# Attention stage: a scratch tile and periodic GpSimd memsets between the indirect row gathers

A Trainium2 kernel in raw Bass, reviewed for correctness before it was run.

## The reference

~~~python
import numpy as np
import jax
import jax.numpy as jnp
def _softmax(x, axis=-1):
    return jax.nn.softmax(x, axis=axis)
def _gelu(x):
    return jax.nn.gelu(x, approximate=True)
def _silu(x):
    return jax.nn.silu(x)
def _sigmoid(x):
    return jax.nn.sigmoid(x)
def _layernorm(x, axis=-1, eps=1e-05):
    m = jnp.mean(x, axis=axis, keepdims=True)
    v = jnp.var(x, axis=axis, keepdims=True)
    return (x - m) / jnp.sqrt(v + eps)
def _scatter_add(tgt, idx, src, axis=0):
    return tgt.at[idx].add(src)
def _segment_sum(src, seg, n):
    return jax.ops.segment_sum(src, seg, n)
kernel_name = 'mk_gnn_resnorm_d4_gnn_r32_61b624'
def setup_inputs(seed: int=0):
    np.random.seed(seed)
    _w = jnp.asarray
    def _rec_inputs():
        import jax
        import jax.numpy as jnp
        _gk = jax.random.key(seed)
        x = -0.000202 + 1 * jax.random.normal(jax.random.fold_in(_gk, 1), (3125, 64), jnp.float32)
        src = jax.random.randint(jax.random.fold_in(_gk, 2), (100000,), 0, 3125, jnp.int32)
        dst = jax.random.randint(jax.random.fold_in(_gk, 3), (100000,), 0, 3125, jnp.int32)
        _o = jnp.argsort(dst, stable=True)
        src = src[_o]
        dst = dst[_o]
        edge_attr_64 = 0.000189758 + 1.00013 * jax.random.normal(jax.random.fold_in(_gk, 13), (100000, 64), jnp.float32)
        edge_type_8 = jax.random.randint(jax.random.fold_in(_gk, 15), (100000,), 0, 8, jnp.int32)
        return (x, src, dst, edge_attr_64, edge_type_8)
    x, src, dst, edge_attr_64, edge_type_8 = _rec_inputs()
    def _L0_gnn_setup():
        import jax, jax.numpy as jnp
        import numpy as np
        NEG_SLOPE = 0.2
        def _gat_relation(x, src, dst, mask, N, Wr, a_src, a_dst, br):
            h = x @ Wr
            s = h @ a_src
            d = h @ a_dst
            e = jax.nn.leaky_relu(s[src] + d[dst], negative_slope=NEG_SLOPE)
            e = jnp.where(mask, e, -jnp.inf)
            m = jax.ops.segment_max(e, dst, num_segments=N)
            w = jnp.where(mask, jnp.exp(e - m[dst]), 0.0)
            denom = jax.ops.segment_sum(w, dst, num_segments=N)
            alpha = w / denom[dst]
            msg = alpha[:, None] * h[src]
            return jax.ops.segment_sum(msg, dst, num_segments=N) + br
        key = jax.random.key(seed)
        ks = jax.random.split(key, 9)
        N, E, D, F, R = (3125, 50000, 64, 64, 8)
        x = jax.random.normal(ks[0], (N, D), dtype=jnp.float32)
        edge_index = jax.random.randint(ks[1], (2, E), 0, N, dtype=jnp.int32)
        edge_type = jax.random.randint(ks[2], (E,), 0, R, dtype=jnp.int32)
        W_self = jax.random.normal(ks[3], (D, F), dtype=jnp.float32) * 0.1
        b_self = jax.random.normal(ks[4], (F,), dtype=jnp.float32) * 0.1
        W = jax.random.normal(ks[5], (R, D, F), dtype=jnp.float32) * 0.1
        att_src = jax.random.normal(ks[6], (R, F), dtype=jnp.float32) * 0.1
        att_dst = jax.random.normal(ks[7], (R, F), dtype=jnp.float32) * 0.1
        bias = jax.random.normal(ks[8], (R, F), dtype=jnp.float32) * 0.1
        return {'x': x, 'edge_index': edge_index, 'edge_type': edge_type, 'W_self': W_self, 'b_self': b_self, 'W': W, 'att_src': att_src, 'att_dst': att_dst, 'bias': bias}
    _L0_gnn_all = _L0_gnn_setup()
    _L0_gnn_in = {k: v for k, v in _L0_gnn_all.items() if k in ('W_self', 'b_self', 'W', 'att_src', 'att_dst', 'bias')}
    del _L0_gnn_all
    def _L1_gnn_setup():
        import jax, jax.numpy as jnp
        import numpy as np
        N_NODES = 3125
        N_EDGES = 50000
        D_IN = 64
        D_OUT = 64
        key = jax.random.key(seed)
        k1, k2, k3, k4, k5 = jax.random.split(key, 5)
        feat = jax.random.normal(k1, (N_NODES, D_IN), dtype=jnp.float32)
        weight1 = jax.random.normal(k2, (D_IN, D_OUT), dtype=jnp.float32) * (1.0 / np.sqrt(D_IN))
        weight2 = jax.random.normal(k3, (D_IN, D_OUT), dtype=jnp.float32) * (1.0 / np.sqrt(D_IN))
        src = jax.random.randint(k4, (N_EDGES,), 0, N_NODES, dtype=jnp.int32)
        dst = jax.random.randint(k5, (N_EDGES,), 0, N_NODES, dtype=jnp.int32)
        return {'feat': feat, 'weight1': weight1, 'weight2': weight2, 'src': src, 'dst': dst}
    _L1_gnn_all = _L1_gnn_setup()
    _L1_gnn_in = {k: v for k, v in _L1_gnn_all.items() if k in ('weight1', 'weight2')}
    del _L1_gnn_all
    def _L2_gnn_setup():
        import jax, jax.numpy as jnp
        import numpy as np
        N_NODES = 50000
        N_EDGES = 25000
        D = 64
        N_LAYERS = 3
        key = jax.random.key(seed)
        ks = jax.random.split(key, 5)
        x = jax.random.normal(ks[0], (N_NODES, D), dtype=jnp.float32)
        edge_index = jax.random.randint(ks[1], (2, N_EDGES), 0, N_NODES, dtype=jnp.int64)
        scale = 1.0 / np.sqrt(D)
        W_msg = jax.random.normal(ks[2], (N_LAYERS, D, D), dtype=jnp.float32) * scale
        W_self = jax.random.normal(ks[3], (N_LAYERS, D, D), dtype=jnp.float32) * scale
        b = jax.random.normal(ks[4], (N_LAYERS, D), dtype=jnp.float32) * 0.01
        return {'x': x, 'edge_index': edge_index, 'W_msg': W_msg, 'W_self': W_self, 'b': b}
    _L2_gnn_all = _L2_gnn_setup()
    _L2_gnn_in = {k: v for k, v in _L2_gnn_all.items() if k in ('W_msg', 'W_self', 'b')}
    del _L2_gnn_all
    def _L3_gnn_setup():
        import jax, jax.numpy as jnp
        import numpy as np
        N_NODES = 50000
        N_EDGES = 25000
        D_NODE = 64
        D_EDGE = 64
        D_H = 128
        D_U = 32
        D_OUT = 64
        N_GRAPHS = 16
        key = jax.random.key(seed)
        ks = jax.random.split(key, 16)
        x = jax.random.normal(ks[0], (N_NODES, D_NODE), dtype=jnp.float32)
        edge_index = jax.random.randint(ks[1], (2, N_EDGES), 0, N_NODES, dtype=jnp.int64)
        edge_attr = jax.random.normal(ks[2], (N_EDGES, D_EDGE), dtype=jnp.float32)
        u = jax.random.normal(ks[3], (N_GRAPHS, D_U), dtype=jnp.float32)
        batch = jnp.sort(jax.random.randint(ks[4], (N_NODES,), 0, N_GRAPHS, dtype=jnp.int64))
        s = 0.05
        W1 = jax.random.normal(ks[5], (D_H, D_NODE + D_EDGE), dtype=jnp.float32) * s
        b1 = jax.random.normal(ks[6], (D_H,), dtype=jnp.float32) * s
        W2 = jax.random.normal(ks[7], (D_H, D_H), dtype=jnp.float32) * s
        b2 = jax.random.normal(ks[8], (D_H,), dtype=jnp.float32) * s
        Wa = jax.random.normal(ks[9], (D_H, D_NODE + D_H + D_U), dtype=jnp.float32) * s
        ba = jax.random.normal(ks[10], (D_H,), dtype=jnp.float32) * s
        Wb = jax.random.normal(ks[11], (D_OUT, D_H), dtype=jnp.float32) * s
        bb = jax.random.normal(ks[12], (D_OUT,), dtype=jnp.float32) * s
        return {'x': x, 'edge_index': edge_index, 'edge_attr': edge_attr, 'u': u, 'batch': batch, 'W1': W1, 'b1': b1, 'W2': W2, 'b2': b2, 'Wa': Wa, 'ba': ba, 'Wb': Wb, 'bb': bb}
    _L3_gnn_all = _L3_gnn_setup()
    _L3_gnn_in = {k: v for k, v in _L3_gnn_all.items() if k in ('u', 'W1', 'b1', 'W2', 'b2', 'Wa', 'ba', 'Wb', 'bb')}
    del _L3_gnn_all
    return {'x': x, 'src': src, 'dst': dst, 'edge_attr_64': edge_attr_64, 'edge_type_8': edge_type_8, 'L0_gnn_W_self': _L0_gnn_in['W_self'], 'L0_gnn_b_self': _L0_gnn_in['b_self'], 'L0_gnn_W': _L0_gnn_in['W'], 'L0_gnn_att_src': _L0_gnn_in['att_src'], 'L0_gnn_att_dst': _L0_gnn_in['att_dst'], 'L0_gnn_bias': _L0_gnn_in['bias'], 'L1_gnn_weight1': _L1_gnn_in['weight1'], 'L1_gnn_weight2': _L1_gnn_in['weight2'], 'L2_gnn_W_msg': _L2_gnn_in['W_msg'], 'L2_gnn_W_self': _L2_gnn_in['W_self'], 'L2_gnn_b': _L2_gnn_in['b'], 'L3_gnn_u': _L3_gnn_in['u'], 'L3_gnn_W1': _L3_gnn_in['W1'], 'L3_gnn_b1': _L3_gnn_in['b1'], 'L3_gnn_W2': _L3_gnn_in['W2'], 'L3_gnn_b2': _L3_gnn_in['b2'], 'L3_gnn_Wa': _L3_gnn_in['Wa'], 'L3_gnn_ba': _L3_gnn_in['ba'], 'L3_gnn_Wb': _L3_gnn_in['Wb'], 'L3_gnn_bb': _L3_gnn_in['bb']}
def reference(x, src, dst, edge_attr_64, edge_type_8, L0_gnn_W_self, L0_gnn_b_self, L0_gnn_W, L0_gnn_att_src, L0_gnn_att_dst, L0_gnn_bias, L1_gnn_weight1, L1_gnn_weight2, L2_gnn_W_msg, L2_gnn_W_self, L2_gnn_b, L3_gnn_u, L3_gnn_W1, L3_gnn_b1, L3_gnn_W2, L3_gnn_b2, L3_gnn_Wa, L3_gnn_ba, L3_gnn_Wb, L3_gnn_bb):
    import jax
    import jax.numpy as jnp
    def _L0_gnn_ref(x, edge_index, edge_type, W_self, b_self, W, att_src, att_dst, bias):
        import jax, jax.numpy as jnp
        import numpy as np
        NEG_SLOPE = 0.2
        def _gat_relation(x, src, dst, mask, N, Wr, a_src, a_dst, br):
            h = x @ Wr
            s = h @ a_src
            d = h @ a_dst
            e = jax.nn.leaky_relu(s[src] + d[dst], negative_slope=NEG_SLOPE)
            e = jnp.where(mask, e, -jnp.inf)
            m = jax.ops.segment_max(e, dst, num_segments=N)
            w = jnp.where(mask, jnp.exp(e - m[dst]), 0.0)
            denom = jax.ops.segment_sum(w, dst, num_segments=N)
            alpha = w / denom[dst]
            msg = alpha[:, None] * h[src]
            return jax.ops.segment_sum(msg, dst, num_segments=N) + br
        N = x.shape[0]
        R = W.shape[0]
        loops = jnp.arange(N, dtype=edge_index.dtype)
        src = jnp.concatenate([edge_index[0], loops])
        dst = jnp.concatenate([edge_index[1], loops])
        ones_loops = jnp.ones((N,), dtype=bool)
        out = x @ W_self + b_self
        for r in range(R):
            mask = jnp.concatenate([edge_type == r, ones_loops])
            out = out + _gat_relation(x, src, dst, mask, N, W[r], att_src[r], att_dst[r], bias[r])
        return out
    def _L1_gnn_ref(feat, weight1, weight2, src, dst):
        import jax, jax.numpy as jnp
        import numpy as np
        N_NODES = 3125
        N_EDGES = 50000
        D_IN = 64
        D_OUT = 64
        N = feat.shape[0]
        ones_e = jnp.ones(src.shape[0], dtype=feat.dtype)
        out_deg = jnp.clip(jax.ops.segment_sum(ones_e, src, num_segments=N), 1.0)
        feat_n = feat * jax.lax.rsqrt(out_deg)[:, None]
        h_src = feat_n[src]
        copy_sum = jax.ops.segment_sum(h_src, dst, num_segments=N)
        inner_sum = jax.ops.segment_sum(h_src * feat_n[dst], dst, num_segments=N)
        rst = copy_sum @ weight1 + inner_sum @ weight2
        in_deg = jnp.clip(jax.ops.segment_sum(ones_e, dst, num_segments=N), 1.0)
        rst = rst * jax.lax.rsqrt(in_deg)[:, None]
        return rst
    def _L2_gnn_ref(x, edge_index, W_msg, W_self, b):
        import jax, jax.numpy as jnp
        import numpy as np
        N_NODES = 50000
        N_EDGES = 25000
        D = 64
        N_LAYERS = 3
        n = x.shape[0]
        src, dst = (edge_index[0], edge_index[1])
        n_layers = W_msg.shape[0]
        for i in range(n_layers):
            msg = x[src] @ W_msg[i]
            agg = jax.ops.segment_sum(msg, dst, num_segments=n)
            x = x @ W_self[i] + agg + b[i]
            if i < n_layers - 1:
                x = jax.nn.relu(x)
        return x
    def _L3_gnn_ref(x, edge_index, edge_attr, u, batch, W1, b1, W2, b2, Wa, ba, Wb, bb):
        import jax, jax.numpy as jnp
        import numpy as np
        N_NODES = 50000
        N_EDGES = 25000
        D_NODE = 64
        D_EDGE = 64
        D_H = 128
        D_U = 32
        D_OUT = 64
        N_GRAPHS = 16
        row, col = (edge_index[0], edge_index[1])
        h = jnp.concatenate([x[col], edge_attr], axis=1)
        h = jax.nn.relu(h @ W1.T + b1)
        h = jax.nn.relu(h @ W2.T + b2)
        n = x.shape[0]
        summed = jax.ops.segment_sum(h, row, num_segments=n)
        cnt = jax.ops.segment_sum(jnp.ones((h.shape[0],), dtype=h.dtype), row, num_segments=n)
        agg = summed / jnp.maximum(cnt, 1.0)[:, None]
        z = jnp.concatenate([x, agg, u[batch]], axis=1)
        z = jax.nn.relu(z @ Wa.T + ba)
        return z @ Wb.T + bb
    edge_index = jnp.stack([src, dst])
    batch0 = jnp.zeros((3125,), jnp.int32)
    x = _layernorm(x + _L0_gnn_ref(x, edge_index, edge_type_8, L0_gnn_W_self, L0_gnn_b_self, L0_gnn_W, L0_gnn_att_src, L0_gnn_att_dst, L0_gnn_bias), axis=-1)
    x = _layernorm(x + _L1_gnn_ref(x, L1_gnn_weight1, L1_gnn_weight2, src, dst), axis=-1)
    x = _layernorm(x + _L2_gnn_ref(x, edge_index, L2_gnn_W_msg, L2_gnn_W_self, L2_gnn_b), axis=-1)
    x = _layernorm(x + _L3_gnn_ref(x, edge_index, edge_attr_64, L3_gnn_u, batch0, L3_gnn_W1, L3_gnn_b1, L3_gnn_W2, L3_gnn_b2, L3_gnn_Wa, L3_gnn_ba, L3_gnn_Wb, L3_gnn_bb), axis=-1)
    return x
_drawn_inputs = setup_inputs
def setup_inputs(seed=0):
    import zlib
    import numpy as np
    out = dict(_drawn_inputs(seed))
    spreads = {}
    factors = {'edge_attr_64': 8.0,
     'L0_gnn_att_dst': 19.931,
     'L2_gnn_b': 45.351,
     'L3_gnn_b1': 8.0,
     'L3_gnn_W2': 3.07,
     'L3_gnn_b2': 8.0,
     'L3_gnn_ba': 2.878}
    for name, (base, spread) in spreads.items():
        noise = np.random.default_rng([zlib.crc32(name.encode()), seed]).standard_normal(out[name].shape)
        drawn = base * np.exp(spread * noise) if base else spread * noise
        out[name] = jnp.asarray(drawn.astype(out[name].dtype))
    for name, factor in factors.items():
        out[name] = (out[name] * factor).astype(out[name].dtype)
    return out
~~~

## The kernel before

This version passed the check below.

Parts that the change does not touch are left out, as marked.

~~~python
from contextlib import ExitStack
import concourse.bass as bass
from concourse import mybir
from concourse.alu_op_type import AluOpType as ALU
ACT = mybir.ActivationFunctionType
AX = mybir.AxisListType.X
F32 = mybir.dt.float32
BF16 = mybir.dt.bfloat16
F16 = mybir.dt.float16
I32 = mybir.dt.int32
U32 = mybir.dt.uint32
P = 128
N = 3125
E = 100000
D = 64
R = 8
H = 128
DU = 32
NT = -(-N // P)
NP = NT * P
PAD_NODE = -(-N // 16) * 16
EC = -(-E // P)
EP = EC * P
GN = P // R
NG = PAD_NODE // GN + 1
GW = 208
B = 8
NB0 = -(-((E + (NG - 1) * (P - 1)) // P + -(-(EP - E) // P)) // (2 * B)) * 2
NB3 = -(-(EC + NT + 1) // (2 * B)) * 2
NV = P * B
CR = (EP + P) // (20 * P) * P
MW = 7
RW = MW + D
TW = D + 2
SPARE = NP
NACC = 4
BIG = float(2.0 ** 100)
SLOPE = 0.2
EPS = 1e-5
CW = 512
DC = -(-NP // CW)
RING = 6
AW = NT * GN
SW = AW + NT
SLOTS = NB0 * B + 1
PG = NP // GN
CG = CW // GN
HELD = 4
AHEAD = 1
FIRST_TILES = 12
LEAD = 3
ZW = (NP + P) // 8
# ... lines 53 to 62 left out
class Stage(ExitStack):
# ... lines 64 to 70 left out
    def semaphore(self, name):
        self.sems.append(self.nc.alloc_semaphore(name=name))
        return self.sems[-1]
def constants(nc, k):
    with Stage(nc) as c:
        const_step = c.semaphore("const_step")
# ... lines 77 to 116 left out
def edge_keys(nc, k):
    with Stage(nc) as c:
        def sb(name, shape, dt=F32):
            return c.enter_context(nc.sbuf_tensor(name, shape, dt))
        def sem(name):
            return c.semaphore(name)
# ... lines 123 to 141 left out
        hist = c.enter_context(nc.psum_tensor("hist", [P, P], F32))
        folded = c.enter_context(nc.psum_tensor("folded", [P, 512], F32))
# ... lines 144 to 173 left out
        h_ps = c.enter_context(nc.psum_tensor("h_ps", [P, 2, CW], F32))
        s_ps = c.enter_context(nc.psum_tensor("s_ps", [P, 2, CW], F32))
        w_ps = c.enter_context(nc.psum_tensor("w_ps", [P, CW], F32))
# ... lines 177 to 382 left out
def node_tables(nc, k):
    with Stage(nc) as c:
        def sb(name, shape, dt=F32):
            return c.enter_context(nc.sbuf_tensor(name, shape, dt))
        def sem(name):
            return c.semaphore(name)
# ... lines 389 to 397 left out
        v_ps = c.enter_context(nc.psum_tensor("v_ps", [P, 4, CW], F32))
# ... lines 399 to 452 left out
def group_records(nc, k):
    with Stage(nc) as c:
        def sb(name, shape, dt=F32):
            return c.enter_context(nc.sbuf_tensor(f"gr_{name}", shape, dt))
        def sem(name):
            return c.semaphore(f"gr_{name}")
        iota_group = sb("iota_group", [P, GW])
        below = sb("below", [P, P], BF16)
        ones = sb("ones", [P, P], BF16)
        next_place = sb("next_place", [P, GW])
        hot = sb("hot", [P, GW], BF16)
        places = sb("places", [P, GW])
        scrap = sb("scrap", [P, GW])
        place = sb("place", [P, 1])
        place_i = sb("place_i", [P, 1], U32)
        rec = sb("rec", [P, RW])
        before = c.enter_context(nc.psum_tensor("gr_before", [P, CW], F32))
        column = c.enter_context(nc.psum_tensor("gr_column", [P, CW], F32))
        copied, masks_ready, step_sem, hot_ready = sem("copied"), sem("masks_ready"), sem("step"), sem("hot_ready")
        counted, place_ready, loaded, placed = sem("counted"), sem("place_ready"), sem("loaded"), sem("placed")
        passed, skipped, tail_copied = sem("passed"), sem("skipped"), sem("tail_copied")
        block = c.enter_context(nc.Block())
        def disorder(engine):
            return nc.values_load_multi_w_load_instructions(
                k.unsorted_i[0:1, 0:1], engines=[engine], min_val=0, max_val=EP,
                skip_runtime_bounds_check_because="a number of edges")[1][0]
        @block.sync
        def _(sp):
            with sp.If(disorder(mybir.EngineType.SP) > 0):
                sp.dma_start(k.meta_copy, k.meta[0:EP, :]).then_inc(copied, 16)
                sp.dma_start(k.attr[EP:EP + P, :], k.edge_attr[EP:EP + P, :]).then_inc(tail_copied, 16)
                sp.wait_ge(tail_copied, 16)
                sp.wait_ge(copied, 16)
                meta = k.meta_copy.rearrange("(p j) c -> p (j c)", p=P)
                features = k.edge_attr[0:EP, :].rearrange("(p j) c -> p (j c)", p=P)
                sp.dma_start(rec[:, 0:MW], meta[:, 0:MW]).then_inc(loaded, 16)
                sp.dma_start(rec[:, MW:RW], features[:, 0:D]).then_inc(loaded, 16)
                with sp.Fori(1, EC) as j:
                    sp.wait_ge(placed, j * 32)
                    sp.dma_start(rec[:, 0:MW], meta[:, bass.ds(j * MW, MW)]).then_inc(loaded, 16)
                    sp.dma_start(rec[:, MW:RW], features[:, bass.ds(j * D, D)]).then_inc(loaded, 16)
            with sp.Else():
                sp.sem_inc(skipped, 1)
        @block.gpsimd
        def _(pool):
            with pool.If(disorder(mybir.EngineType.Pool) > 0):
                nc.gpsimd.iota(iota_group[:], [[1, GW]], base=0, channel_multiplier=0,
                               allow_small_or_imprecise_dtypes=True).then_inc(masks_ready, 1)
                nc.gpsimd.tensor_copy(ones[:], k.ones_f[:]).then_inc(masks_ready, 1)
                nc.gpsimd.tensor_copy(below[:], k.below[:]).then_inc(masks_ready, 1)
                with pool.Fori(0, EC) as j:
                    pool.wait_ge(loaded, j * 32 + 32)
                    pool.wait_ge(place_ready, j + 1)
                    pool.sem_inc(passed, 1)
                    pool.indirect_dma_start(k.attr, bass.IndirectOffsetOnAxis(place_i[:, 0:1], 0), rec[:, MW:RW], None
                                            ).then_inc(placed, 16)
                    pool.indirect_dma_start(k.meta, bass.IndirectOffsetOnAxis(place_i[:, 0:1], 0), rec[:, 0:MW], None
                                            ).then_inc(placed, 16)
                pool.wait_ge(placed, 32 * EC)
            with pool.Else():
                pool.sem_inc(skipped, 1)
        @block.tensor
        def _(pe):
            with pe.If(disorder(mybir.EngineType.PE) > 0):
                pe.wait_ge(masks_ready, 3)
                with pe.Fori(0, EC) as j:
                    pe.wait_ge(hot_ready, j + 1)
                    pe.matmul(before[:, 0:GW], below[:], hot[:], start=True, stop=True)
                    pe.matmul(column[:, 0:GW], ones[:], hot[:], start=True, stop=True).then_inc(counted, 1)
            with pe.Else():
                pe.sem_inc(skipped, 1)
        @block.vector
        def _(dve):
            v = nc.vector
            ch = Chain(dve, step_sem)
            steps = 3
            def body(j, first):
                ch.wait()
                v.tensor_tensor(hot[:], k.group_f[:, bass.ds(j, 1)].to_broadcast([P, GW]), iota_group[:],
                                ALU.is_equal).then_inc(hot_ready, 1)
                dve.wait_ge(counted, j + 1)
                ch.step(v.tensor_tensor(places[:], before[:, 0:GW], next_place[:], ALU.add))
                ch(v.scalar_tensor_tensor(scrap[:], places[:], 1.0, hot[:], ALU.mult, ALU.mult, accum_out=place[:]))
                ch.step(v.tensor_tensor(next_place[:], column[:, 0:GW], next_place[:], ALU.add))
                if not first:
                    dve.wait_ge(placed, j * 32)
                v.tensor_copy(place_i[:], place[:]).then_inc(place_ready, 1)
            with dve.If(disorder(mybir.EngineType.DVE) > 0):
                v.tensor_copy(next_place[:], k.starts[:]).then_inc(step_sem, 1)
                dve.wait_ge(masks_ready, 3)
                ch.begin(1)
                body(0, True)
                with dve.Fori(1, EC) as j:
                    ch.begin(j * steps + 1)
                    body(j, False)
            with dve.Else():
                dve.sem_inc(skipped, 1)
class Chain:
    def __init__(self, eng, sem):
        self.eng, self.sem, self.base, self.n = eng, sem, 0, 0
    def begin(self, base):
        self.base, self.n = base, 0
    def __call__(self, ins):
        self.n += 1
        ins.then_inc(self.sem, 1)
    def wait(self, back=0):
        self.eng.wait_ge(self.sem, self.base + (self.n - back))
    def step(self, ins):
        self(ins)
        self.wait()
class Turn:
    def __init__(self, o, it=None):
        self.o, self.it = o, it
    def __call__(self, per, more=0):
        return self.o * per + more if self.it is None else self.it * (RING * per) + (self.o * per + more)
    def round(self, d):
        r = (self.o + d) // RING
        return r if self.it is None else self.it + r
    def pairs(self, d):
        r = (self.o + d) // 2
        return r if self.it is None else self.it * (RING // 2) + r
    def has(self, d):
        return self.it is not None or 0 <= self.o + d < NB0
    def after(self, d):
        return self.o >= d
def turns(eng, first, step):
    for o in range(first, RING):
        step(Turn(o))
    whole = NB0 // RING - 1
    with eng.Fori(0, whole) as it:
        for o in range(RING):
            step(Turn(RING + o, it))
    for o in range(RING * (whole + 1), NB0 + 2):
        step(Turn(o))
def attention(nc, k):
    with Stage(nc) as c:
        def sb(name, shape, dt=F32):
            return c.enter_context(nc.sbuf_tensor(f"at_{name}", shape, dt))
        def ps(name, shape, dt=F32):
            return c.enter_context(nc.psum_tensor(name, shape, dt))
        def sem(name):
            return c.semaphore(f"at_{name}")
        rec = sb("rec_s", [P, RING, B, MW])
        hs = sb("hs", [P, RING, B, TW])
        key = sb("key", [P, 2, 2, B])
        miss = sb("miss", [P, 2, B, P])
        far = sb("far", [P, 2, B, P])
        low_hot = sb("src_low_hot", [P, 2, B, P], F16)
        pair_hot = sb("pair_hot", [P, 2, B, SW], F16)
        count = sb("count_s", [P, 2, B + 1, SW], F16)
        hit = sb("hit", [P, 2, B, P])
        hit_t = sb("hit_t", [P, 2, B, P], BF16)
        top = sb("top", [P, 2, B + 1])
        run = sb("run", [P, 2, B + 1])
        old = sb("old", [P, 2, B])
        best = sb("best", [P, 2, B])
        best_rest = sb("best_rest", [P, 2, B])
        pick = sb("pick", [P, 2, 6, B], BF16)
        drawn = sb("drawn", [P, 2, B, 2])
        lrelu_old = sb("lrelu_old", [P, 2, B])
        fade_in = sb("fade_in", [P, 2, B])
        fade = sb("fade", [P, 3, B])
        zed = sb("zed", [P, 2, B])
        lz = sb("lz", [P, 2, B])
        weight = sb("weight", [P, 2, B])
        hw = sb("hw", [P, 2, B, TW])
        masked = ps("masked", [P, B, P])
        picked = ps("picked", [P, CW])
        sums = ps("sums_ps", [P, 2, CW])
        near = ps("near_ps", [P, 2, CW])
        rec_loaded = [sem(f"rec_loaded{s}") for s in range(RING)]
        gathered = [sem(f"gathered{s}") for s in range(RING)]
        best_step, fade_step, zed_step, key_step = sem("best_step"), sem("fade_step"), sem("zed_step"), sem("key_step")
        parts_step = sem("parts_step")
        hot_ready, far_ready, masked_ready, top_ready = (sem("hot_ready"), sem("far_ready"), sem("masked_ready"),
                                                            sem("top_ready"))
        hit_ready, hit_t_ready, fade_asked, fade_ready = (sem("hit_ready"), sem("hit_t_ready"), sem("fade_asked"),
                                                          sem("fade_ready"))
        pick_ready, picked_ready, zed_taken, weight_asked = (sem("pick_ready"), sem("picked_ready"), sem("zed_taken"),
                                                             sem("weight_asked"))
        weight_ready, hw_ready, sums_ready, acc_step = (sem("weight_ready"), sem("hw_ready"), sem("sums_ready"),
                                                        sem("acc_step"))
        near_ready, count_ready, count_written = (sem("near_ready"), sem("count_ready"),
                                                  [sem("count_written0"), sem("count_written1")])
        deg_added, dst_copied = sem("deg_added"), sem("dst_copied")
        iota_ready, run_start, passed = sem("iota_ready"), sem("run_start"), sem("passed")
        acc_loaded, sums_zeroed, rec_written = sem("acc_loaded"), sem("sums_zeroed"), sem("records_written")
        iota_high = sb("iota_high", [P, NT])
        block = c.enter_context(nc.Block())
        PARTS = NB0 // RING - 1
        @block.sync
        def _(sp):
            def load(n, d):
                s = (n.o + d) % RING
                _, offs = nc.values_load_multi_w_load_instructions(
                    k.att_row[0:1, 0, bass.ds(n(B, d * B), B)], engines=[mybir.EngineType.SP],
                    min_val=0, max_val=EP, skip_runtime_bounds_check_because="clamped to the table's end")
                if n.after(RING - d):
                    sp.wait_ge(gathered[s], n.round(d) * (16 * B))
                    sp.sem_inc(passed, 1)
                    sp.wait_ge(hot_ready, n(1, d + 1 - RING))
                for u in range(B):
                    sp.dma_start(rec[:, s, u, :], k.meta[bass.ds(offs[u], P), :]).then_inc(rec_loaded[s], 16)
            def records(it, rows):
                to = nc.values_load_multi_w_load_instructions(
                    k.aside_i[0:1, 0:1], engines=[mybir.EngineType.SP], min_val=0, max_val=EP + P,
                    skip_runtime_bounds_check_because="0 or EP + P")[1][0]
                sp.dma_start(k.attr[bass.ds(to + it * CR, rows), :].rearrange("(p r) f -> p (r f)", p=P),
                             k.edge_attr[bass.ds(it * CR, rows), :].rearrange("(p r) f -> p (r f)", p=P)
                             ).then_inc(rec_written, 16)
            def step(n):
                if n.has(4):
                    load(n, 4)
                if n.it is not None and n.o == RING:
                    records(n.it, CR)
            for o in range(4):
                load(Turn(o), 0)
            sp.dma_start(k.acc[:], k.table[0:(NG + 1) * P, :].rearrange("(g k) f -> k g f", k=P)).then_inc(acc_loaded, 16)
            turns(sp, 0, step)
            for a in range(NACC):
                for i in range(8):
                    sp.dma_start(k.sums_flat[a].rearrange("(p r) h -> p (r h)", p=P)[:, i * ZW:(i + 1) * ZW],
                                 k.zero[:]).then_inc(sums_zeroed, 16)
            records(PARTS, EP + P - PARTS * CR)
            sp.wait_ge(rec_written, 16 * (PARTS + 1))
            sp.wait_ge(sums_zeroed, 128 * NACC)
            for s in range(2):
                sp.wait_ge(count_written[s], 16 * (NB0 // 2))
        @block.gpsimd
        def _(pool):
            def step(n):
                if not n.has(0):
                    return
                s = n.o % RING
                pool.wait_ge(rec_loaded[s], (n.round(0) + 1) * (16 * B))
                if n.after(RING):
                    pool.wait_ge(hw_ready, n(1, 1 - RING))
                pool.sem_inc(passed, 1)
                for u in range(B):
                    if n.after(LEAD):
                        pool.wait_ge(near_ready, n(B, u + 1 - LEAD * B))
                        pool.sem_inc(passed, 1)
                    pool.indirect_dma_start(hs[:, s, u, :], None, k.table,
                                            bass.IndirectOffsetOnAxis(rec[:, s, u, 0:1].bitcast(U32), 0)
                                            ).then_inc(gathered[s], 16)
            nc.gpsimd.iota(iota_high[:], [[1, NT]], base=0, channel_multiplier=0,
                           allow_small_or_imprecise_dtypes=True).then_inc(iota_ready, 1)
            turns(pool, 0, step)
        @block.scalar
        def _(act):
            a = nc.scalar
            def turned(n, d, h):
                s, half = (n.o + d) % 2, slice(4 * h, 4 * h + 4)
                act.wait_ge(masked_ready, n(2, 2 * d + h + 1))
                if h == 0:
                    if n.after(2 - d):
                        act.wait_ge(picked_ready, n(1, d - 1))
                    a.copy(pick[:, s, 0:3], k.dst_parts[:, :, bass.ds(n(B, d * B), B)]).then_inc(dst_copied, 1)
                a.activation(hit_t[:, s, half], masked[:, half], ACT.Identity, bias=k.ones_f[:, 0:1],
                             scale=1.0 / BIG).then_inc(hit_t_ready, 1)
            def hits(n, h):
                s, half = n.o % 2, slice(4 * h, 4 * h + 4)
                if h == 0:
                    act.wait_ge(far_ready, n(1, 1))
                    if n.after(2):
                        act.wait_ge(sums_ready, n(1, -1))
                a.activation(hit[:, s, half], far[:, s, half], ACT.Identity, bias=k.ones_f[:, 0:1],
                             scale=1.0 / BIG).then_inc(hit_ready, 1)
            def keep(n, d, i):
                if i == 0 and n.after(2 - d):
                    act.wait_ge(count_written[(n.o + d) % 2], n.pairs(d) * 16)
                act.wait_ge(near_ready, n(B, d * B + i + 1))
                a.copy(count[:, (n.o + d) % 2, i, 0:AW], near[:, (n.o + d) % 2, 0:AW]).then_inc(count_ready, 1)
            def store(n, d):
                act.wait_ge(count_ready, n(B, d * B + B))
                act.dma_start(k.slots[:, bass.ds(n(B, d * B), B), :], count[:, (n.o + d) % 2, 0:B]
                              ).then_inc(count_written[(n.o + d) % 2], 16)
            def step(n):
                if n.has(1):
                    keep(n, 1, 0)
                    keep(n, 1, 1)
                if n.has(-1):
                    act.wait_ge(weight_asked, n(1))
                    a.activation(weight[:, (n.o + 1) % 2], lz[:, (n.o + 1) % 2], ACT.Exp).then_inc(weight_ready, 1)
                if n.has(1):
                    keep(n, 1, 2)
                if n.has(0):
                    hits(n, 0)
                if n.has(1):
                    keep(n, 1, 3)
                if n.has(0):
                    act.wait_ge(fade_asked, n(1, 1))
                    a.activation(fade[:, n.o % 3], fade_in[:, n.o % 2], ACT.Exp).then_inc(fade_ready, 1)
                if n.has(1):
                    keep(n, 1, 4)
                if n.has(0):
                    hits(n, 1)
                if n.has(1):
                    keep(n, 1, 5)
                    turned(n, 1, 0)
                    keep(n, 1, 6)
                    turned(n, 1, 1)
                    keep(n, 1, 7)
                    store(n, 1)
            turns(act, -1, step)
        @block.tensor
        def _(pe):
            def scores(n, d, h):
                if h == 0:
                    pe.wait_ge(far_ready, n(1, d + 1))
                    if n.after(1 - d):
                        pe.wait_ge(top_ready, n(1, d))
                for u in range(4 * h, 4 * h + 4):
                    t = pe.transpose(masked[:, u, :], far[:, (n.o + d) % 2, u, :], k.ident[:])
                t.then_inc(masked_ready, 1)
            def picks(n, h):
                s = n.o % 2
                if h == 0:
                    pe.wait_ge(pick_ready, n(1, 1))
                    pe.wait_ge(dst_copied, n(1, 1))
                    pe.wait_ge(hit_t_ready, n(2, 2))
                    if n.after(1):
                        pe.wait_ge(zed_taken, n(1))
                for u in range(4 * h, 4 * h + 4):
                    m = pe.matmul(picked[:, 6 * u:6 * u + 6], hit_t[:, s, u, :], pick[:, s, :, u], start=True, stop=True)
                if h == 1:
                    m.then_inc(picked_ready, 1)
            def gather_sums(n, d, h):
                s = (n.o + d) % 2
                if h == 0:
                    pe.wait_ge(hw_ready, n(1, d + 1))
                    pe.wait_ge(hit_ready, n(2, 2 * d + 2))
                    if n.after(1 - d):
                        pe.wait_ge(acc_step, n(B, d * B))
                for u in range(4 * h, 4 * h + 4):
                    m = pe.matmul(sums[:, u // 4, (u % 4) * TW:(u % 4 + 1) * TW], hit[:, s, u, :], hw[:, s, u, :],
                                  start=True, stop=True)
                if h == 1:
                    m.then_inc(sums_ready, 1)
            def carries(n, d):
                s, past = (n.o + d) % 2, (n.o + d + 1) % 2
                _, at = nc.values_load_multi_w_load_instructions(
                    k.start_row[0:1, bass.ds(n(1, d), 1), 0:2].rearrange("a p c -> a (p c)"),
                    engines=[mybir.EngineType.PE], min_val=0, max_val=B,
                    skip_runtime_bounds_check_because="a visit of a batch, or the zeros behind it")
                if n.after(1 - d):
                    pe.wait_ge(count_ready, n(B, d * B))
                    if n.after(2 - d):
                        pe.wait_ge(deg_added, n(1, d - 1))
                else:
                    pe.wait_ge(run_start, 5)
                for i in range(2):
                    pe.matmul(near[:, s, 0:SW], k.carry_by[:, i, :],
                              count[:, past, bass.ds(at[i], 1), :].rearrange("p i c -> p (i c)"), start=(i == 0), stop=False)
            def counts(n, d, i):
                s = (n.o + d) % 2
                if i:
                    pe.wait_ge(count_ready, n(B, d * B + i))
                pe.matmul(near[:, s, 0:SW], low_hot[:, s, i, :], pair_hot[:, s, i, :], start=False,
                          stop=True, skip_group_check=(i > 0)).then_inc(near_ready, 1)
            def step(n):
                if n.has(1):
                    carries(n, 1)
                    pe.wait_ge(hot_ready, n(1, 2))
                    counts(n, 1, 0)
                if n.has(-2):
                    gather_sums(n, -2, 0)
                if n.has(1):
                    counts(n, 1, 1)
                if n.has(-2):
                    gather_sums(n, -2, 1)
                if n.has(1):
                    counts(n, 1, 2)
                    scores(n, 1, 0)
                    counts(n, 1, 3)
                    scores(n, 1, 1)
                    counts(n, 1, 4)
                if n.has(0):
                    picks(n, 0)
                if n.has(1):
                    counts(n, 1, 5)
                if n.has(0):
                    picks(n, 1)
                if n.has(1):
                    counts(n, 1, 6)
                    counts(n, 1, 7)
            turns(pe, -1, step)
        @block.vector
        def _(dve):
            v = nc.vector
            def pairs(n, d, u):
                return v.tensor_scalar(pair_hot[:, (n.o + d) % 2, u, 0:AW], k.iota_wide[:],
                                       rec[:, (n.o + d) % RING, u, 1:2], None, ALU.is_equal)
            def update(groups, n, d, u):
                a = k.acc[:, bass.ds(groups[u], 1), :].rearrange("p g f -> p (g f)")
                if n.after(1 - d) or u:
                    dve.wait_ge(acc_step, n(B, d * B + u))
                v.scalar_tensor_tensor(a, a, fade[:, (n.o + d) % 3, u:u + 1],
                                       sums[:, u // 4, (u % 4) * TW:(u % 4 + 1) * TW], ALU.mult, ALU.add
                                       ).then_inc(acc_step, 1)
            def step(n):
                here, back, next2, past = n.has(0), n.has(-1), n.has(2), n.has(-2)
                s, w = n.o % 2, (n.o + 1) % 2
                vis = bass.ds(n(B), B) if here else None
                fresh = k.fresh[:, bass.ds(n(1), 1), :].rearrange("p a u -> p (a u)") if here else None
                if here:
                    dve.wait_ge(masked_ready, n(2, 2))
                    dve.wait_ge(hit_t_ready, n(2, 2))
                    v.tensor_reduce(top[:, s, 1:B + 1], masked[:], AX, ALU.max).then_inc(top_ready, 1)
                if n.has(1):
                    q = (n.o + 1) % RING
                    dve.wait_ge(gathered[q], (n.round(1) + 1) * (16 * B))
                    dve.wait_ge(key_step, n(2, 4))
                    if n.after(1):
                        dve.wait_ge(hit_ready, n(2))
                    v.scalar_tensor_tensor(far[:, w], miss[:, w], -BIG, hs[:, q, :, D + 1:D + 2].to_broadcast([P, B, P]),
                                           ALU.mult, ALU.add).then_inc(far_ready, 1)
                if back:
                    dve.wait_ge(picked_ready, n(1))
                    v.tensor_reduce(drawn[:, w], picked[:, 0:6 * B].rearrange("p (u w i) -> p u w i", w=2, i=3), AX,
                                    ALU.add).then_inc(zed_taken, 1)
                if here:
                    dve.wait_ge(top_ready, n(1, 1))
                    v.tensor_tensor(top[:, s, 1:B + 1], top[:, s, 1:B + 1], k.dst_v[:, vis], ALU.add).then_inc(best_step, 1)
                if back:
                    dve.wait_ge(zed_taken, n(1))
                    v.tensor_tensor(zed[:, w], hs[:, (n.o - 1) % RING, :, D + 1], drawn[:, w, :, 0], ALU.add).then_inc(zed_step, 1)
                if here:
                    dve.wait_ge(best_step, n(3, 1))
                    v.tensor_tensor(top[:, s, 1:B + 1], top[:, s, 1:B + 1], k.self_v[:, vis], ALU.max).then_inc(best_step, 1)
                if back:
# ... lines 884 to 966 left out
def finish_attention(nc, k):
    with Stage(nc) as c:
        def sb(name, shape, dt=F32):
            return c.enter_context(nc.sbuf_tensor(name, shape, dt))
        def sem(name):
            return c.semaphore(name)
# ... lines 973 to 978 left out
        self_ps = c.enter_context(nc.psum_tensor("self_ps", [P, 4, CW], F32))
        group_ps = c.enter_context(nc.psum_tensor("group_ps", [P, 3, CW], F32))
        bias_ps = c.enter_context(nc.psum_tensor("bias_ps", [P, CW], F32))
# ... lines 982 to 1041 left out
def layernorm(nc, k, name, x_t=None, ahead=()):
    with Stage(nc) as c:
        def sb(n, shape, dt=F32):
            return c.enter_context(nc.sbuf_tensor(f"{name}_{n}", shape, dt))
        def sem(n):
            return c.semaphore(f"{name}_{n}")
# ... lines 1048 to 1051 left out
        turned = c.enter_context(nc.psum_tensor(f"{name}_turned", [P, 7, CW], F32))
# ... lines 1053 to 1115 left out
def neighbour_sum(nc, k, layer, order):
# ... lines 1117 to 1120 left out
    with Stage(nc) as c:
        def sb(n, shape, dt=F32):
            return c.enter_context(nc.sbuf_tensor(f"{name}_{n}", shape, dt))
        def sem(n):
            return c.semaphore(f"{name}_{n}")
        S = 5
        M = D + 1 if degree else D
# ... lines 1128 to 1130 left out
        total = c.enter_context(nc.psum_tensor(f"{name}_total", [P, 6, CW], F32))
        extra_ps = c.enter_context(nc.psum_tensor(f"{name}_extra_ps", [P, CW], F32))
# ... lines 1133 to 1353 left out
def degree_layer(nc, k):
    with Stage(nc) as c:
        def sb(n, shape, dt=F32):
            return c.enter_context(nc.sbuf_tensor(f"deg_{n}", shape, dt))
        def sem(n):
            return c.semaphore(f"deg_{n}")
        M = D + 1
# ... lines 1361 to 1365 left out
        turned = c.enter_context(nc.psum_tensor("deg_turned", [P, 7, CW], F32))
# ... lines 1367 to 1425 left out
def message_layers(nc, k, orders):
    with Stage(nc) as c:
        def sb(n, shape, dt=F32):
            return c.enter_context(nc.sbuf_tensor(f"msg_{n}", shape, dt))
        def sem(n):
            return c.semaphore(f"msg_{n}")
        L, S = 3, 5
# ... lines 1433 to 1441 left out
        total = c.enter_context(nc.psum_tensor("msg_total", [P, 3, CW], F32))
        prod = c.enter_context(nc.psum_tensor("msg_prod", [P, 2, CW], F32))
        turned = c.enter_context(nc.psum_tensor("msg_turned", [P, 2, CW], F32))
        extra_ps = c.enter_context(nc.psum_tensor("msg_extra_ps", [P, CW], F32))
# ... lines 1446 to 1702 left out
def edge_tables(nc, k):
    with Stage(nc) as c:
        def sb(n, shape, dt=F32):
            return c.enter_context(nc.sbuf_tensor(f"et_{n}", shape, dt))
        def sem(n):
            return c.semaphore(f"et_{n}")
# ... lines 1709 to 1719 left out
        ps = c.enter_context(nc.psum_tensor("et_ps", [P, 7, CW], F32))
# ... lines 1721 to 1842 left out
def edge_loop(nc, k):
    with Stage(nc) as c:
        def sb(n, shape, dt=F32):
            return c.enter_context(nc.sbuf_tensor(f"el_{n}", shape, dt))
        def ps(n, shape, dt=F32):
            return c.enter_context(nc.psum_tensor(f"el_{n}", shape, dt))
        def sem(n):
            return c.semaphore(f"el_{n}")
# ... lines 1851 to 1881 left out
        IT = NB3 // 2
        Q = 2 * NB3
# ... lines 1884 to 2110 left out
def node_update(nc, k, out):
    with Stage(nc) as c:
        def sb(n, shape, dt=F32):
            return c.enter_context(nc.sbuf_tensor(f"nu_{n}", shape, dt))
        def sem(n):
            return c.semaphore(f"nu_{n}")
        T = ((0, 8), (8, 16), (16, NT))
        G = len(T)
# ... lines 2119 to 2129 left out
        ps = c.enter_context(nc.psum_tensor("nu_ps", [P, 7, CW], F32))
        ps_u = c.enter_context(nc.psum_tensor("nu_ps_u", [P, CW], F32))
# ... lines 2132 to 2285 left out
def gnn_stack_kernel(nc, x_rows, x_cols, src, dst, edge_type, edge_attr, w_cat, w_t, att_src, att_dst,
# ... lines 2287 to 2295 left out
    def dram(name, shape, dt=F32):
        return nc.dram_tensor(name, shape, dt, kind="Internal").ap()
# ... lines 2298 to 2308 left out
    with ExitStack() as c:
        def sb(name, shape, dt=F32):
            return c.enter_context(nc.sbuf_tensor(name, shape, dt))
# ... lines 2312 to 2340 left out
        with ExitStack() as c0:
            def sb0(name, shape, dt=F32):
                return c0.enter_context(nc.sbuf_tensor(name, shape, dt))
            k.zero = sb0("zero", [P, ZW])
            with ExitStack() as ck:
                k.group_f = ck.enter_context(nc.sbuf_tensor("group_f", [P, EC], F32))
                k.starts = ck.enter_context(nc.sbuf_tensor("starts", [P, GW], F32))
# ... lines 2348 to 2350 left out
            with ExitStack() as c1:
                def sb1(name, shape, dt=F32):
                    return c1.enter_context(nc.sbuf_tensor(name, shape, dt))
# ... lines 2354 to 2363 left out
        with ExitStack() as c2:
            def sb2(name, shape, dt=F32):
                return c2.enter_context(nc.sbuf_tensor(name, shape, dt))
# ... lines 2367 to 2369 left out
            k.chunk_loaded = [c2.enter_context(nc.semaphore(f"chunk_loaded{s}")) for s in range(HELD)]
# ... lines 2371 to 2379 left out
        with ExitStack() as c3:
            def sb3(name, shape, dt=F32):
                return c3.enter_context(nc.sbuf_tensor(name, shape, dt))
# ... lines 2383 to 2392 left out
            k.el_loaded = [c3.enter_context(nc.semaphore(f"el_rec_loaded{s}")) for s in range(2)]
# ... lines 2394 to 2396 left out
def layout(i):
# ... lines 2398 to 2402 left out
    arrays = {
# ... lines 2404 to 2412 left out
        "b2_rows": np.tile(i["L3_gnn_b2"][None], (3, 1)),
# ... lines 2414 to 2417 left out
def kernel(**inputs):
# ... lines 2419 to 2423 left out
    for name, a in layout({name: np.asarray(a) for name, a in inputs.items()}).items():
        arrays[f"in_{name}"] = a
        args.append(nc.dram_tensor(f"in_{name}", a.shape, mybir.dt.from_np(a.dtype), kind="ExternalInput").ap())
    args.append(nc.dram_tensor("out", (N, D), F32, kind="ExternalOutput").ap())
# ... lines 2428 to 2430 left out
~~~

## The change

The attention stage gathers eight blocks of 128 table rows per batch with indirect DMAs issued from the GpSimd queue. This version spaces those gathers out: after every fourth one the GpSimd engine clears a private 512-column tile, `pause`. That holds back the next descriptors a little and leaves the DMA engines freer for the record loads and count stores. The tile carries no data, so the computed values are meant to stay the same.

~~~diff
--- before.py
+++ after.py
@@ -637,8 +637,9 @@
         deg_added, dst_copied = sem("deg_added"), sem("dst_copied")
         iota_ready, run_start, passed = sem("iota_ready"), sem("run_start"), sem("passed")
         acc_loaded, sums_zeroed, rec_written = sem("acc_loaded"), sem("sums_zeroed"), sem("records_written")
         iota_high = sb("iota_high", [P, NT])
+        pause = sb("pause", [P, CW])
         block = c.enter_context(nc.Block())
         PARTS = NB0 // RING - 1
         @block.sync
         def _(sp):
@@ -694,8 +695,10 @@
                         pool.sem_inc(passed, 1)
                     pool.indirect_dma_start(hs[:, s, u, :], None, k.table,
                                             bass.IndirectOffsetOnAxis(rec[:, s, u, 0:1].bitcast(U32), 0)
                                             ).then_inc(gathered[s], 16)
+                    if u % 4 == 3:
+                        nc.gpsimd.memset(pause[:], 0.0)
             nc.gpsimd.iota(iota_high[:], [[1, NT]], base=0, channel_multiplier=0,
                            allow_small_or_imprecise_dtypes=True).then_inc(iota_ready, 1)
             turns(pool, 0, step)
         @block.scalar
~~~

## The check

The check is the build for the chip, then a run in the instruction-level simulator with its race detector on. The run must end, and the outputs must be finite and agree with the reference within bounds. The ways it can end:

A. it passes
B. a data race: two accesses to the same memory (SBUF, PSUM or DRAM) that nothing orders, a PSUM bank conflict among them
C. a semaphore race: a wait that different increments can meet, or an increment or clear that is not ordered with a wait and can change what the wait sees
D. deadlock or hang: instructions wait on each other for ever, whether the build finds the cycle, the simulator stops, or the run times out
E. NaN or inf turns up in an output or on the way
F. wrong values: finite, but they differ from the reference by more than the check allows
G. a read of memory that was never written or still holds another tile's data, or an access out of bounds
H. the build refuses the kernel: no space, an operand or instruction that the hardware rules do not allow, or a check of the builder such as low-precision accumulation
I. the chip stops the program with an error

## The review, before the run

The change adds one SBUF tensor, `pause = sb("pause", [P, CW])`, and one instruction, `nc.gpsimd.memset(pause[:], 0.0)`, issued when `u % 4 == 3`. No semaphore, wait, index or existing buffer is altered.

**`pause` against itself (least trust).** The pool `step` runs for every batch 0..121. NB0 is 122: six turns before the loop, 19 × 6 in it, and two of the tail, the others being stopped by `n.has(0)`. Two memsets per turn make 244 writes of the same 2 KiB per partition. None carries `then_inc`, so only program order on GpSimd stands between one write and the next.

Nothing reads the tile, so a stale read is impossible. The Trainium skill's "GPSIMD Engine Reference" warns of a Pool instruction that reads partitions a different core wrote. Here core k writes partitions 16k..16k+15 in every memset, so each byte always has the same core as its writer, in queue order, and always the value 0.0. A detector that demands a semaphore even for same-engine write-after-write would object. The visible code does not settle this, because its other repeated writes are mostly ordered through a reader.

**`pause` against other tensors.** It is a separate allocation in the stage, so it does not alias `hs`, `rec` or `iota_high`. After the stage its bytes may be reused. The last memset has no completion semaphore, so this rests on the end of `nc.Block()` draining the engines. There are also further GpSimd instructions behind most memsets, but the last one follows the final gather.

**SBUF space.** The attention tiles add up to about 81 KB per partition: `hs` 12,672, `pair_hot` 13,600, `count` 15,300, `miss`, `far` and `hit` 8,192 each, `low_hot` and `hit_t` 4,096 each, `hw` 4,224, the rest small. `k.acc` is 198 × 66 × 4 = 52,272. The per-visit tables are perhaps 30 KB more, with constants and node data on top in lines not shown. Against about 208 KiB usable, 2,048 more bytes probably fit; this cannot be closed exactly.

**Semaphore counts.** `gathered[s]` still rises by 16 × 8 per turn, matching `(n.round(1) + 1) * (16 * B)` on the vector engine and `n.round(d) * (16 * B)` on sync. `near_ready`, `hw_ready`, `rec_loaded` and `passed` are unchanged. The memset adds no increment, so no wait can be met by a new source.

**Deadlock.** The memset waits for nothing. A gather of turn n needs `near_ready` of turn n−3 and `hw_ready` of turn n−6, as before. Delaying descriptor generation adds no edge to that graph. DVE and GpSimd can block one another on the shared SBUF port pair, but only for the length of one instruction.

**Gathers still in flight.** `hs[:, s, u, :]` is reused after six turns, guarded by `pool.wait_ge(hw_ready, n(1, 1 - RING))`. The record slot is guarded by sync's wait on `gathered[s]`. Both are semaphore conditions and hold at any pool speed, so slower issue exposes no hidden timing assumption.

**PSUM.** GpSimd touches none. `masked` 2, `picked` 1, `sums` 2 and `near` 2 remain seven banks.

**Operand rules.** The memset writes a plain fp32 SBUF tile of 128 partitions at a static address. It is issued through `nc.gpsimd` inside the loop body like the existing indirect DMA work, and uses no register.

**Numerics and uninitialised reads.** `pause` feeds no arithmetic and is never read. All other instructions and their operands are identical, so outputs should match the previous passing version.

The remaining doubt is the unsignalled repeated write, then space.

Chances: A 63%, B 24%, C 1%, D 2%, E 0%, F 1%, G 1%, H 7%, I 1%.

Forecast: A.

## The result

The version failed with a data race.

~~~text
RaceCondition: Single-core race (core 0)
WRITE(at_pause) without proper synchronization with prior op WRITE(at_pause) which is Pool instruction #46, but this WRITE is only synchronized with Pool instructions through #40.
Prior Instruction I-2155 :  PL Memset out=[dt.float32@at_pause_set:[[512, 128], [1, 512]]] mode=Const constant=0 
Current Instruction I-2168 :  PL Memset out=[dt.float32@at_pause_set:[[512, 128], [1, 512]]] mode=Const constant=0 
~~~

## The repair

A later version passed the same check. Against the failing version:

~~~diff
--- before.py
+++ after.py
@@ -633,18 +633,19 @@
         weight_ready, hw_ready, sums_ready, acc_step = (sem("weight_ready"), sem("hw_ready"), sem("sums_ready"),
                                                         sem("acc_step"))
         near_ready, count_ready, count_written = (sem("near_ready"), sem("count_ready"),
                                                   [sem("count_written0"), sem("count_written1")])
         deg_added, dst_copied = sem("deg_added"), sem("dst_copied")
         iota_ready, run_start, passed = sem("iota_ready"), sem("run_start"), sem("passed")
         acc_loaded, sums_zeroed, rec_written = sem("acc_loaded"), sem("sums_zeroed"), sem("records_written")
         iota_high = sb("iota_high", [P, NT])
         pause = sb("pause", [P, CW])
+        paused = sem("paused")
         block = c.enter_context(nc.Block())
         PARTS = NB0 // RING - 1
         @block.sync
         def _(sp):
             def load(n, d):
                 s = (n.o + d) % RING
                 _, offs = nc.values_load_multi_w_load_instructions(
                     k.att_row[0:1, 0, bass.ds(n(B, d * B), B)], engines=[mybir.EngineType.SP],
                     min_val=0, max_val=EP, skip_runtime_bounds_check_because="clamped to the table's end")
@@ -691,19 +692,21 @@
                 pool.sem_inc(passed, 1)
                 for u in range(B):
                     if n.after(LEAD):
                         pool.wait_ge(near_ready, n(B, u + 1 - LEAD * B))
                         pool.sem_inc(passed, 1)
                     pool.indirect_dma_start(hs[:, s, u, :], None, k.table,
                                             bass.IndirectOffsetOnAxis(rec[:, s, u, 0:1].bitcast(U32), 0)
                                             ).then_inc(gathered[s], 16)
                     if u % 4 == 3:
-                        nc.gpsimd.memset(pause[:], 0.0)
+                        nc.gpsimd.memset(pause[:], 0.0).then_inc(paused, 1)
+                        pool.wait_ge(paused, n(2, u // 4 + 1))
+                        pool.sem_inc(passed, 1)
             nc.gpsimd.iota(iota_high[:], [[1, NT]], base=0, channel_multiplier=0,
                            allow_small_or_imprecise_dtypes=True).then_inc(iota_ready, 1)
             turns(pool, 0, step)
         @block.scalar
         def _(act):
             a = nc.scalar
             def turned(n, d, h):
                 s, half = (n.o + d) % 2, slice(4 * h, 4 * h + 4)
                 act.wait_ge(masked_ready, n(2, 2 * d + h + 1))
~~~

## Which parts matter

Each of these was run through the same check:

- only the part of the repair at lines 642 to 642 (from `block = c.enter_context(nc.Block())`) of the failing version: failed with a data race, as before

## Why

The fault is one instruction issued many times into one tile: `nc.gpsimd.memset(pause[:], 0.0)`. It has no `then_inc`, and no wait for its completion stands between it and the next memset of the same bytes. `pause` is a single buffer, so every memset after the first rewrites what an earlier one wrote.

With `NB0` = 122 turns and memsets at `u` = 3 and `u` = 7, there are 244 writes. No semaphore in the stage observes the completion of any of them.

The message names this pair: a Memset of `at_pause_set`, then another Memset of it, both on Pool. It says the later write "is only synchronized with Pool instructions through #40", while the earlier write is #46. The checker therefore does not count GpSimd program order as ordering two writes of the same bytes. The waits that Pool does perform, on `rec_loaded`, `hw_ready` and `near_ready`, vouch only for older work. None of them is raised by the memset.

The instruction ids fit two memsets of one turn whose offset is at least `LEAD`. There, each of the four `u` between them emits a wait on `near_ready`, a `sem_inc` and an indirect DMA, which makes 12 instructions. The second memset is then the 13th after the first, and 2168 − 2155 = 13. From `u` = 7 to the next such turn's `u` = 3 there would be at least 15. This assumes one id per emitted instruction. If an indirect DMA takes three ids, the same 13 fits the two memsets of a turn below `LEAD`, such as turn 0, where only four indirect DMAs stand between them.

The evidence does not settle which turn it was or how the checker arrives at #40. The stage's first memset comes after the `iota` and four gathers, so it would be #46 if waits and `sem_inc` are not numbered and #40 is the last Pool instruction before the stage. On that reading this is the stage's first pair.

In the repair, the memset gains `.then_inc(paused, 1)`, and `pool.wait_ge(paused, n(2, u // 4 + 1))` follows it. The wait values run 1, 2 in turn 0 and 3, 4 in turn 1, up to 243, 244 in turn 121. In the loop, `it * 12` is added for the two increments of each of six turns, so the sequence continues without a gap.

Each wait asks for exactly the number of memsets issued so far. Only the memset raises `paused`, so the wait passes only when the latest memset has finished. The memset itself waits for nothing, so no cycle arises. This is real ordering between the writes, and it also means the last memset has completed before Pool leaves its stream.

The line `paused = sem("paused")` only allocates the semaphore. Run by itself, it failed with the race as before.

The increment and the wait were not run apart from `pool.sem_inc(passed, 1)`. That last line repeats the form the stage already uses after several Pool waits. It adds nothing to the order of the two memsets, which the wait already fixes. Whether the check would pass without it is not run.

Removing the memset would also remove the conflict, and so should a tile per memset in flight with a completion wait before reuse. Both are not run as changes to this version, though the kernel before had no memset there and passed.

## On a chip

Probably only the checker objects: the Trainium skill's "GPSIMD Engine Reference" says each Q7 core serves its own 16 partitions of every instruction and moves to the next one when its share is done, so the same core rewrites the same bytes. The code adds that the value is always 0.0 and that no shown line reads `pause`, so even swapped writes would leave the same contents. No chip run is shown.

## The review in hindsight

The review found the exact place, called it the least trusted and gave B 24%, yet chose A. It wrote that "only program order on GpSimd stands between one write and the next", which is the fault. It then reasoned about the silicon: same core, same value, no reader. Those arguments concern harm; the check's letter B is about two accesses that nothing orders, and a detector need not look at values or readers.

The step that went wrong was leaving open whether same-engine order counts: "The visible code does not settle this, because its other repeated writes are mostly ordered through a reader."

The visible code leaned one way. `Chain.step` makes the vector engine wait on a semaphore for its own earlier instruction. In `group_records`, `scrap` is written every trip and read nowhere in the shown lines. Its write still goes through `ch(...)`, and the following `ch.step` waits for it before the next trip, although the same instruction also writes `place`, which is read next and needs that wait anyway. In `attention`, `update` puts `dve.wait_ge(acc_step, ...)` between DVE updates of `k.acc`, which also read what they rewrite.

The skill page that the review cited also says consecutive Pool instructions are not a barrier between Q7 cores. A kernel that pays for waits on its own engine this often was evidence that an unsignalled rewrite would be flagged.

Its closing of the semaphore counts, the deadlock and the in-flight gathers was not contradicted, as none of these was the reported failure.

## What to carry to other kernels

When an instruction is added off TensorE that writes a scratch tile more than once, find the wait or explicit drain that orders each write after the one before, even on one engine and even if nobody reads the tile. Waits already in the stream help only if their chain covers the latest write; here the order known to the checker reached #40 and the write was #46. That a race is harmless in value does not make it pass a race detector. Give the write its own increment and a wait whose value counts every trip.
